# A change to a kernel

A Trainium2 kernel in raw Bass. Each change is traced through the code before it is run; then its result is given, and at the end why.

## The inputs

The reference program's inputs, by name, type and shape:

~~~text
L0_attn_x: float32 [4, 256, 256]
L0_attn_q_kernel: float32 [16, 256, 128]
L0_attn_kv_kernel: float32 [2, 8, 256, 128]
L0_attn_out_kernel: float32 [16, 128, 256]
L0_attn_q_norm_scale: float32 [128]
L0_attn_k_norm_scale: float32 [128]
L0_ffn_w_gate: float32 [256, 1024]
L0_ffn_w_up: float32 [256, 1024]
L0_ffn_w_down: float32 [1024, 256]
L1_attn_W_K: float32 [16, 128, 256]
L1_attn_W_Q: float32 [16, 128, 256]
L1_attn_W_V: float32 [16, 128, 256]
L1_attn_W_O: float32 [256, 2048]
L1_ffn_W1: float32 [1024, 256]
L1_ffn_W2: float32 [256, 1024]
L1_ffn_W3: float32 [1024, 256]
~~~

## The kernel

This version passes the check below. Parts that the changes do not touch are left out, as marked.

~~~python
from contextlib import ExitStack
import concourse.bass as bass
# ... lines 3 to 8 stand in the diff
P = 128
D = 256
NC = D // P
TOK = 1024
TILES = TOK // P
DH = 128
# ... lines 15 to 19 left out
ATTN_SCALE = 0.08838834764831845
# ... lines 21 to 23 left out
WA = (1024, 1536)
WA_FFN = 2048
WB = 512
WB_FFN = 1024
FIRST_SLOT, LOOP_FROM, LOOP_STEP, LOOPS, LAST_SLOT = -5, 11, 16, 3, 70
FIRST_TAIL = UNITS - 8 + 7
TAIL_SLOT = UNITS - 4
# ... lines 31 to 36 stand in the diff
    return it is not None or 0 <= c < UNITS
def need(eng, sem, it, c, per=1):
    if it is not None:
        eng.wait_ge(sem, it * (LOOP_STEP * per) + max(c, 1))
    elif c > 0:
        eng.wait_ge(sem, c)
def need_pairs(eng, sem, it, c, per_pair):
    if it is not None:
        eng.wait_ge(sem, it * (2 * per_pair) + c)
    elif c > 0:
        eng.wait_ge(sem, c)
def in_parts(L, it, m):
    return it is not None or FIRST_SPLIT[L] <= m < SPLIT_VALUES
def build(nc, x_in, wa, wax, wb, wdown0, w2t, consts, scales, out):
    with ExitStack() as ctx:
        def sb(name, shape, dt=F32):
            return ctx.enter_context(nc.sbuf_tensor(name, shape, dt))
        def sem(name):
            return ctx.enter_context(nc.semaphore(name))
        bank = [ctx.enter_context(nc.psum_tensor(f"bank{i}", [P, 512], F32)) for i in range(8)]
        S_BANK, PJ_BANK, TQ_BANK, PT_BANK, O_BANK, OP_BANK = 0, 2, 4, 5, 6, 7
# ... lines 58 to 61 left out
        a_w = [[sb(f"a_{part}{s}", [P, WA_FFN], F32R) for part in ("hi", "lo")] for s in range(2)]
        b_w = [[sb(f"b_{part}{s}", [P, WB_FFN], F32R) for part in ("hi", "lo")] for s in range(2)]
        with ExitStack() as whole:
# ... lines 65 to 69 left out
            v = sb1("v", [P, 2, TILES, 2 * DH])
# ... lines 71 to 84 left out
        def q_part(part, hh):
            return q_parts[:, 2 * hh + part, :]
        def k_part(part, hh, half):
            return ((k_gate[:, 0, :], k_gate[:, 1, :]), (k_last[:, 0, :], k_last[:, 1, :]),
                    (k_raw0[:, :], k_raw1[:, :]), (k_v[:, 0, :], k_v[:, 1, :]))[2 * hh + part][half]
        def v_plain(L, slot, t):
            return v[:, slot, t // 2 if L == 1 and slot == 0 else t, :]
        enc = [sb("enc_hi", [P, 2, TOK], F32R), sb("enc_lo", [P, 2, TOK], F32R)]
# ... lines 93 to 98 stand in the diff
        sumsq = sb("sumsq", [P, 2, 3])
        meansq = sb("meansq", [P, 2, 3])
        rms_r = sb("rms_r", [P, TILES, 3])
        cst = sb("cst", [P, 1536])
        scl = sb("scl", [P, 4, DH])
# ... lines 104 to 106 left out
        sin_c = cst[:, 512:768].rearrange("p (i d) -> p i d", i=2)
# ... lines 108 to 129 left out
        with ExitStack() as first_layer:
# ... lines 131 to 134 left out
            cos_t = sb0("cos_t", [P, 2, 3, DH])
            sin_t = sb0("sin_t", [P, 2, 3, DH])
        v_early = sb("v_early", [P, 2, 2, 512], F32R)
        turned = [turned0, sb("turned1", [P, 2, 2, 256], F32R)]
        def v_part(L, part, slot, e):
            if L == 0:
                return b_w[slot][part][:, WB + e * DH:WB + (e + 1) * DH]
            if e < 2:
# ... lines 143 to 149 stand in the diff
        s_sin, s_cos, s_second = (sem(n) for n in ("sin_made", "cos_made", "second_head_tables"))
        ln = {n: sem("ln_" + n) for n in ("stats", "mv", "ve", "r", "xn", "turned", "hi", "lo")}
        names = ("scores", "max", "exp", "rinv", "pt", "ptev", "pv", "ehi", "elo", "op", "opadd0", "opadd",
                 "proj", "vproj", "qkev", "vev", "sq", "ms", "rp", "rot", "radd", "roped", "tq", "tqev",
                 "a0hi", "a0", "ahi", "a", "bhi", "b", "ptlo", "vlo", "qklo")
        at = [{n: sem(f"L{L}_{n}") for n in names} for L in range(2)]
        raw_as = [[sem(f"L{L}_raw_a{s}") for s in range(2)] for L in range(2)]
        raw_bs = [[sem(f"L{L}_raw_b{s}") for s in range(2)] for L in range(2)]
        fnames = ("whi", "w", "gate", "up", "silu", "h", "abs", "cmp", "hs", "hi", "lo", "whi2", "w2", "down", "xadd")
# ... lines 159 to 164 stand in the diff
            late = [[(f"x{s}", s, main + c, c) for c in range(0, rest, 512)] for s in range(2)]
            first = [("a9", 1, c, c) for c in range(0, main, 512)]
            ps = first + late[1] if f == 0 else late[0] + late[1] + first
            if f == 1:
# ... lines 169 to 172 left out
        def pieces_until(f, last):
            return max(i + 1 for i, p in enumerate(pieces[f]) if p[0] == last)
# ... lines 175 to 180 left out
        def ln_dve_bn(dve, st, t):
            nc.vector.bn_stats(ln_stats[:, t % 4, :], x[:, t, :]).then_inc(ln["stats"], 1)
        def ln_dve_aggr(dve, st, t):
            dve.wait_ge(ln["stats"], 8 * st + t + 1)
            nc.vector.bn_aggr(ln_mv[:, t, :], ln_stats[:, t % 4, :]).then_inc(ln["mv"], 1)
        def ln_dve_ve(dve, st, t):
            dve.wait_ge(ln["mv"], 8 * st + t + 1)
            nc.vector.tensor_scalar(ln_ve[:, t:t + 1], ln_mv[:, t, 1:2], LN_EPS, None, ALU.add).then_inc(ln["ve"], 1)
        def ln_dve_stats(dve, st, *tiles):
            for step in (ln_dve_bn, ln_dve_aggr, ln_dve_ve):
# ... lines 191 to 199 stand in the diff
        def ln_pool_two(pool, st, t):
            pool.wait_ge(ln["ve"], 8 * st + t + 2)
            nc.gpsimd.tensor_tensor(ln_r[:, t:t + 2], ln_ve[:, t:t + 2], neg_half[:, 0:2], ALU.pow).then_inc(ln["r"], 2)
        def ln_pool(pool, st, t):
            i = 8 * st + t
            pool.wait_ge(ln["ve"], i + 1)
            nc.gpsimd.tensor_tensor(ln_r[:, t:t + 1], ln_ve[:, t:t + 1], neg_half[:, 0:1], ALU.pow).then_inc(ln["r"], 1)
        def ln_dve_scale(dve, st, t):
            i = 8 * st + t
            dve.wait_ge(ln["r"], i + 1)
            if i >= 4:
                dve.wait_ge(ln["turned"], i - 3)
            nc.vector.tensor_scalar(xn[:, t % 4, :], x[:, t, :], ln_mv[:, t, 0:1], ln_r[:, t:t + 1],
                                    ALU.subtract, ALU.mult).then_inc(ln["xn"], 1)
        def ln_pe(pe, st, t, bk):
            i = 8 * st + t
            pe.wait_ge(ln["xn"], i + 1)
            for c in range(NC):
                mm = pe.transpose(bank[bk][:, c * P:(c + 1) * P], xn[:, t % 4, c * P:(c + 1) * P], ident)
            mm.then_inc(ln["turned"], 1)
        def ln_act(act, st, t, bk):
            i = 8 * st + t
            act.wait_ge(ln["turned"], i + 1)
            src = bank[bk][:, 0:D].rearrange("p (c t) -> p c t", c=NC)
            nc.scalar.copy(xT[0][:, :, t * P:(t + 1) * P], src).then_inc(ln["hi"], 1)
        def ln_dve_lo(dve, st, t, bk):
            i = 8 * st + t
            dve.wait_ge(ln["hi"], i + 1)
            src = bank[bk][:, 0:D].rearrange("p (c t) -> p c t", c=NC)
            nc.vector.tensor_tensor(xT[1][:, :, t * P:(t + 1) * P], src, xT[0][:, :, t * P:(t + 1) * P].bitcast(F32),
                                    ALU.subtract).then_inc(ln["lo"], 1)
# ... lines 231 to 234 left out
        def pe_scores1(pe, it, c, b, hh):
            s, ps = at[1], bank[S_BANK + c % 2]
            q, k, ts = 2 * hh, 2 * hh + 1, slice(b * P, (b + 1) * P)
            pe.matmul(ps[:, 0:128], qk1[:, 0, q, ts], qk1[:, 0, k, ts], start=True, stop=True)
            if it is not None or c >= SPLIT_SCORES:
                k0 = b % 2 * D
                for i, (l, r) in enumerate(PASSES):
# ... lines 242 to 246 left out
        def pe_scores(pe, L, it, c):
            s = at[L]
            if live(it, c):
# ... lines 250 to 255 left out
                else:
                    need(pe, s["qkev"], it, c - u + 4 * (b // 2) + 2 * hh + 2)
                    if it is not None or c >= SPLIT_SCORES:
# ... lines 259 to 261 left out
                ps = bank[S_BANK + c % 2]
                t0 = b * D
                pe.matmul(ps[:, 0:128], qk[:, q, t0:t0 + 128], qk[:, k, t0:t0 + 128], start=True, stop=True)
                pe.matmul(ps[:, 128:384], qk[:, q, t0 + 128:t0 + 256], qk[:, k, t0:t0 + 256],
                          start=True, stop=True).then_inc(s["scores"], 1)
        def pe_output(pe, L, it, c):
            s = at[L]
            m = c - 6
            if live(it, m):
# ... lines 271 to 280 left out
                elif m == SECOND_OUTPUT_TQ:
# ... lines 282 to 284 left out
                elif m > SECOND_OUTPUT_FROM:
# ... lines 286 to 288 left out
                for h in range(2):
                    for i, (l, r) in enumerate(PASSES):
# ... lines 291 to 293 left out
        def pe_turn_probs(pe, L, it, c):
            s = at[L]
            m = c - 2
            if live(it, m):
                need(pe, s["exp"], it, 2 * m + 2, 2)
                need(pe, s["ptev"], it, m)
                if it is not None or m > FIRST_SPLIT[L]:
                    need(pe, s["ptlo"], it, (m if it is not None else min(m, SPLIT_VALUES)) - FIRST_SPLIT[L])
                for j in range(3):
                    mm = pe.transpose(bank[PT_BANK][:, j * P:(j + 1) * P], probs[:, m % 4, j * P:(j + 1) * P], ident)
                mm.then_inc(s["pt"], 1)
        def pe_values(pe, L, it, c):
            s = at[L]
            m = c - 3
            if live(it, m):
                u = m % 8
                b, hh = u // 2, u % 2
                vc = 0 if L == 0 else hh * DH
# ... lines 312 to 314 left out
                if in_parts(L, it, m):
                    need(pe, s["ptlo"], it, m + 1 - FIRST_SPLIT[L])
                    need_pairs(pe, s["vlo"], it, (m - hh + 2 - FIRST_SPLIT[L]) // 2, 4)
                    for i, (l, r) in enumerate(PASSES):
                        pe.matmul(bank[O_BANK][:, 0:256], v_part(L, l, m // 8 % 2, b)[:, vc:vc + DH], turned[L][:, r, m % 2, :],
                                  start=i == 0, stop=False, skip_group_check=True)
                else:
                    pe.matmul(bank[O_BANK][:, 0:256], v_plain(L, m // 8 % 2, 2 * b)[:, vc:vc + DH], probs_t[:, m % 2, 0:256],
                              start=True, stop=False, skip_group_check=True)
                pe.matmul(bank[O_BANK][:, 128:256], v_plain(L, m // 8 % 2, 2 * b + 1)[:, vc:vc + DH], probs_t[:, m % 2, 256:384],
                          start=False, stop=True, skip_group_check=True).then_inc(s["pv"], 1)
        def pe_turn_heads(pe, L, it, c):
            s = at[L]
            if L == 0:
                m = c + 3
                if live(it, m):
                    need(pe, s["roped"], it, m + 1)
                    need(pe, s["tqev"], it, m)
# ... lines 333 to 338 stand in the diff
                pe_turn_probs(pe, L, it, c)
                pe_output(pe, L, it, c)
                pe_values(pe, L, it, c)
                pe_scores(pe, L, it, c + 1)
                pe_turn_heads(pe, L, it, c)
                return
            if not (L == 1 and it is None and c < 2):
                pe_scores(pe, L, it, c)
            m = c + 5
            if live(it, m):
                t, slot = m % 8, (m // 8) % 2
                if t == 0:
                    if it is None and m == 0:
                        if L == 1:
                            pe.wait_ge(s["a0"], 4)
                    else:
                        need_pairs(pe, s["a"], it, 4 * (m // 8), 4)
                if it is None and m < 8 and (L == 1 or m >= 2):
                    ready = m + 1 if L == 0 else 4 * (m // 4 + 1)
                    pe.wait_ge(ln["lo"], 16 * L + ready)
                ps = bank[PJ_BANK + m % 2]
                if L == 0:
                    need(pe, s["rot"], it, m - 1)
                    if m % 2 == 0 and (it is not None or m - 2 >= FIRST_SPLIT[0]):
                        need_pairs(pe, s["vlo"], it, (m - FIRST_SPLIT[0]) // 2, 4)
                    order = [(g, p) for g in range(NC) for p in PASSES]
                    if it is None and m < 2:
# ... lines 366 to 374 stand in the diff
                else:
                    half, w = t // 4, t % 4
                    need(pe, s["qkev"], it, m - 1)
                    if it is not None or m - 2 >= SPLIT_SCORES:
                        need(pe, s["qklo"], it, m - 1 - SPLIT_SCORES)
                    for i, (g, (l, r)) in enumerate([(g, p) for g in range(NC) for p in PASSES]):
# ... lines 381 to 386 stand in the diff
                if live(it, m):
                    t, slot = m % 8, (m // 8) % 2
                    if it is None and m < 8:
                        pe.wait_ge(ln["lo"], 16 + 4 * (m // 4 + 1))
                    need(pe, s["vev"], it, m)
                    need_pairs(pe, s["vlo"], it, (m + 1) // 2, 4)
                    for i, (g, (l, r)) in enumerate([(g, p) for g in range(NC) for p in PASSES]):
# ... lines 394 to 401 left out
        def act_turned(act, L, it, m):
            s = at[L]
            if live(it, m):
                need(act, s["pt"], it, m + 1)
                need(act, s["pv"], it, m - 1)
                if in_parts(L, it, m):
                    nc.scalar.copy(turned[L][:, 0, m % 2, :], bank[PT_BANK][:, 0:256])
                    nc.scalar.copy(probs_t[:, m % 2, 256:384], bank[PT_BANK][:, 256:384]).then_inc(s["ptev"], 1)
                else:
                    nc.scalar.copy(probs_t[:, m % 2, :], bank[PT_BANK][:, 0:384]).then_inc(s["ptev"], 1)
        def act_slot(act, L, it, c):
# ... lines 413 to 416 left out
            if live(it, m):
# ... lines 418 to 421 left out
                nc.scalar.copy(enc[0][:, hh, b * D:(b + 1) * D], bank[O_BANK][:, 0:D]).then_inc(s["ehi"], 1)
            m = c + 4
            if live(it, m):
                t = m % 8
                need(act, s["proj"], it, m + 1)
                if L == 0:
                    need(act, s["ms"], it, m - 1)
                    for a in range(3):
                        nc.scalar.activation(gate[:, m % 2, a * DH:(a + 1) * DH], bank[PJ_BANK + m % 2][:, a * DH:(a + 1) * DH], ACT.Square,
                                             accum_out=sumsq[:, m % 2, a:a + 1]).then_inc(s["sq"], 1)
                    need(act, s["pv"], it, m - t % 2 - 14)
                    if t % 2 == 0 and (it is not None or m >= FIRST_SPLIT[0]):
                        nc.scalar.copy(v_part(0, 0, m // 8 % 2, t // 2), bank[PJ_BANK + m % 2][:, 384:512])
                    nc.scalar.copy(v[:, m // 8 % 2, t, 0:DH], bank[PJ_BANK + m % 2][:, 384:512]).then_inc(s["vev"], 1)
                else:
                    half, w = t // 4, t % 4
                    need(act, s["scores"], it, m - t + 4 * half - 4)
                    if it is None and m == 0:
# ... lines 440 to 442 left out
                    if it is None and m < SPLIT_SCORES:
                        nc.scalar.copy(dst, src).then_inc(s["qkev"], 1)
                    else:
                        nc.scalar.copy(dst[:, 0, :, :], src[:, 0, :, :])
                        if w % 2 == 0:
                            hi = q_part(0, w // 2)[:, half * D:(half + 1) * D].rearrange("p (b d) -> p b d", b=2)
                            nc.scalar.copy(hi, src[:, 1, :, :]).then_inc(s["qkev"], 1)
                        else:
                            nc.scalar.copy(k_part(0, w // 2, half), bank[PJ_BANK + m % 2][:, :]).then_inc(s["qkev"], 1)
                    if it is None and m == 3:
                        ln_act(act, 2, 6, LN2_BANK[6])
                        ln_act(act, 2, 7, LN2_BANK[7])
                    need(act, s["vproj"], it, m + 1)
                    need(act, s["pv"], it, m - t % 2 - 14)
                    if it is None and m == 0:
                        act.wait_ge(ff[0]["cmp"], 12)
                    elif it is None and m == 8:
                        act.wait_ge(ff[0]["down"], 12)
                    src = bank[TQ_BANK][:, 0:D]
                    if t % 2 == 0 and m // 8 % 2 == 0:
                        nc.scalar.copy(v_part(1, 0, m // 8 % 2, t // 2), src).then_inc(s["vev"], 1)
                    else:
                        if t % 2 == 0:
                            nc.scalar.copy(v_part(1, 0, m // 8 % 2, t // 2), src)
                        nc.scalar.copy(v_plain(1, m // 8 % 2, t), src).then_inc(s["vev"], 1)
# ... lines 468 to 525 left out
        def dve_maxima(dve, L, it, c):
            s = at[L]
            if live(it, c):
                b, hh = c % 8 // 2, c % 2
                for r, (c0, c1) in enumerate(((0, 128), (128, 384))):
                    scale = rms_r[:, 2 * b + r, hh:hh + 1] if L == 0 else -float(DH) ** -0.5
                    nc.vector.tensor_tensor_reduce(out=scores[:, c % 2, c0:c1], in0=bank[S_BANK + c % 2][:, c0:c1],
                                                   in1=mask[L][:, c0:c1], scale=scale, scalar=HIGH, op0=ALU.add, op1=ALU.min,
                                                   accum_out=negmax[:, c % 2, r:r + 1]).then_inc(s["max"], 1)
        def dve_slot(dve, L, it, c):
# ... lines 536 to 554 left out
            if live(it, m):
                t = m % 8
                if L == 1 and (it is not None or m >= SPLIT_SCORES):
                    need(dve, s["qkev"], it, m + 1)
                    half, w = t // 4, t % 4
                    if w % 2 == 0:
                        cs = slice(half * D, (half + 1) * D)
                        parts = [q_part(i, w // 2)[:, cs].rearrange("p (b d) -> p b d", b=2) for i in range(2)]
# ... lines 563 to 571 left out
                if L == 0:
# ... lines 573 to 575 left out
                    nc.vector.tensor_tensor(rot_a[:, m % 2, :], ps[:, 0:384],
                                            cos_t[:, t % 2, :, :].rearrange("p a d -> p (a d)"), ALU.mult)
                    need(dve, s["sq"], it, 3 * m + 3, 3)
                    need(dve, s["rp"], it, m - 1)
                    nc.vector.tensor_scalar(meansq[:, m % 2, :], sumsq[:, m % 2, :], 1.0 / DH, RMS_EPS,
                                            ALU.mult, ALU.add).then_inc(s["ms"], 1)
                    need(dve, s["radd"], it, m - 1)
                    nc.vector.tensor_tensor(
                        rot_b[:, m % 2, :].rearrange("p (a h d) -> p a h d", a=3, h=2),
                        ps[:, 0:384].rearrange("p (a h d) -> p a h d", a=3, h=2)[:, :, ::-1, :],
                        sin_t[:, t % 2, :, :].rearrange("p a (h d) -> p a h d", h=2), ALU.mult).then_inc(s["rot"], 1)
                    if t % 2 == 0 and (it is not None or m >= FIRST_SPLIT[0]):
                        nc.vector.tensor_tensor(v_part(0, 1, m // 8 % 2, t // 2), ps[:, 384:512],
                                                v_part(0, 0, m // 8 % 2, t // 2).bitcast(F32), ALU.subtract).then_inc(s["vlo"], 1)
        def split(hi, lo, src, eng, s_hi, wait, s_lo):
            nc.gpsimd.tensor_tensor(hi, src, zero[:, 0:1].broadcast_to(list(src.shape)), ALU.add).then_inc(s_hi, 1)
            wait()
            nc.gpsimd.tensor_tensor(lo, src, hi.bitcast(F32), ALU.subtract).then_inc(s_lo, 1)
        def pool_slot(pool, L, it, c):
            s = at[L]
            if L == 0:
                m = c + 3
                if live(it, m):
# ... lines 599 to 607 left out
                    nc.gpsimd.tensor_tensor(rot_a[:, m % 2, 256:384], rot_a[:, m % 2, 256:384],
                                            rms_r[:, t, 2:3].broadcast_to([P, DH]), ALU.mult).then_inc(s["roped"], 1)
            m = c + 5
            second = L == 1 and it is None and -2 <= c < 2
            if second or (it is not None or 8 <= m < 64) and m % 2 == 0:
                pair, part = (1, c + 2) if second else (m // 8 + 1, m % 8 // 2)
                w, slot = WA[L] // 4, pair % 2
                if part == 0:
                    need_pairs(pool, raw_as[L][slot], it, 16 * (pair // 2 + 1), 8)
                    need(pool, s["proj"], it, 8 * (pair - 1))
                    if L == 1:
                        need(pool, s["vproj"], it, 8 * (pair - 1))
                    if L == 1 and it is None and pair == 1:
                        pool.wait_ge(ff[0]["up"], 16)
                cs = slice(part * w, (part + 1) * w)
                done = 4 * (pair - 1) + part + 1
# ... lines 624 to 631 stand in the diff
                    need(pool, s["op"], it, 8 * (pair - 1))
                cs = slice(part * w, (part + 1) * w)
                done = 4 * pair + part + 1
                split(b_w[slot][0][:, cs], b_w[slot][1][:, cs], raw_b[:, slot, cs], pool, s["bhi"],
                      lambda: need_pairs(pool, s["bhi"], it, done, 4), s["b"])
# ... lines 637 to 646 left out
        def pe_gate_up(pe, f, k, tiles=range(4)):
# ... lines 648 to 650 left out
            for j in tiles:
                i = 4 * k + j
                r = i % 3
                if j == 0:
                    pe.wait_ge(ln["lo"], base + 4 * (th + 1))
# ... lines 656 to 671 left out
                elif i == 0:
# ... lines 673 to 675 left out
                elif i == 1:
                    pe.wait_ge(L["rot" if f == 0 else "qkev"], UNITS)
                else:
                    pe.wait_ge(L["ptev"], UNITS)
                    pe.wait_ge(ln["lo"], base + 4)
                    if f == 0:
                        pe.wait_ge(L["opadd"], UNITS - 1)
                for up in range(2):
                    ps = bank[2 * r + up]
                    for q, (g, (l, rr)) in enumerate([(g, p) for g in range(NC) for p in PASSES]):
# ... lines 686 to 690 left out
                if i < len(turns):
                    for tile in turns[i]:
                        if tile == 4:
                            pe.wait_ge(L["elo"], UNITS)
                        elif tile == 5:
                            pe.wait_ge(L["opadd"], UNITS)
                        else:
                            pe.wait_ge(ln["lo"], base + tile - 1)
                        ln_pe(pe, 2 * f + 1, tile, 6 + tile % 2)
        def pe_gate_up_part(pe, half):
            s, cs = ff[0], slice(half * D, (half + 1) * D)
            pe.wait_ge(ln["lo"], 8 + 2 * (half + 1))
            for up in range(2):
                for q, (g, (l, rr)) in enumerate([(g, p) for g in range(NC) for p in PASSES]):
                    c0 = g * HID + up * 512
                    mm = pe.matmul(bank[up][:, cs], a_w[0][l][:, c0:c0 + P], xT[rr][:, g, cs], start=q == 0, stop=q == 5)
                if half == 1:
                    mm.then_inc(s["up" if up else "gate"], 1)
        def pe_drain0(pe):
            L = at[0]
            for t in range(4):
# ... lines 712 to 720 left out
                elif t >= 2:
                    pe.wait_ge(ln["lo"], 8 + t - 1)
# ... lines 723 to 731 left out
        def pe_down(pe, f, k, tiles=range(4)):
            s, L = ff[f], at[f]
            t = k % 2
            for tt in tiles:
                d = 4 * k + tt
                if tt == 0:
# ... lines 738 to 741 left out
                    else:
                        pe.wait_ge(s["hi"], 4 * k + 4)
                        pe.wait_ge(s["lo"], 4 * k + 4)
                        if k < 2:
                            need_pieces(pe, f, f"b{t}")
                if d < 2:
                    pe.wait_ge(ln["lo"], 16 * f + 16)
# ... lines 749 to 771 left out
        def pe_last_down1(pe):
# ... lines 773 to 775 left out
            for j in range(4):
                pe.wait_ge(s["hi"], 12 + j + 1)
                pe.wait_ge(s["lo"], 12 + j + 1)
# ... lines 779 to 819 left out
        def act_ln_gate(act, f):
            st = 2 * f + 1
# ... lines 822 to 849 left out
        def act_hi(act, k, tiles=range(4)):
# ... lines 851 to 854 left out
            for j in tiles:
                act.wait_ge(ff[1]["h"], 4 * k + j + 1)
                nc.scalar.copy(encf[0][:, j, :], hid[:, k % 2, j, :]).then_inc(ff[1]["hi"], 1)
# ... lines 858 to 901 left out
        def dve_hidden(dve, f, i):
# ... lines 903 to 910 left out
            if k >= 2 and f == 1:
                dve.wait_ge(s["hi"], 4 * k - 8 + j + 1)
                dve.wait_ge(s["lo"], 4 * k - 8 + j + 1)
            nc.vector.tensor_tensor(hidden(f, k, j), bank[2 * (i % 3) + 1][:, :], gate[:, i % 2, :],
                                    ALU.mult).then_inc(s["h"], 1)
        def dve_ln_hidden(dve, f):
            st = 2 * f + 1
# ... lines 918 to 926 left out
        def dve_drain0(dve):
# ... lines 928 to 930 left out
            def lo(t):
# ... lines 932 to 980 left out
        s_sum, s_vote = sem("beaten_sums"), sem("votes")
# ... lines 982 to 989 left out
        def dve_count(dve, k, step):
            if step == 0:
                dve.wait_ge(ff[0]["cmp"], 3 * k + 3)
                nc.vector.tensor_scalar(flags2[:, 6:8, :], flags2[:, 4:6, :], -1.0, 257.0, ALU.mult, ALU.add).then_inc(s_sum, 1)
# ... lines 994 to 999 left out
        def dve_keep(dve, k, half):
# ... lines 1001 to 1003 left out
            nc.vector.scalar_tensor_tensor(out=h, in0=votes[:, j:j + 2, :], scalar=1.5, in1=h, op0=(ALU.is_ge, ALU.is_lt)[half],
                                           op1=ALU.mult).then_inc(ff[0]["hs"], 2)
        def act_piece(act, n):
            hi, _, source = piece_views(act, 0, n)
            nc.scalar.copy(hi, source).then_inc(ff[0]["whi2"], 1)
        def dve_piece(dve, n):
            hi, lo, source = piece_views(dve, 0, n)
            dve.wait_ge(ff[0]["whi2"], n - POOL_PIECES + 1)
            nc.vector.tensor_tensor(lo, source, hi.bitcast(F32), ALU.subtract).then_inc(ff[0]["w2"], 1)
        A0 = WA[1] // 4
        def act_next_a(act):
            act.wait_ge(raw_as[1][0], 16)
            act.wait_ge(ff[0]["up"], 12)
            for part in range(4):
                cs = slice(part * A0, (part + 1) * A0)
                nc.scalar.copy(a_w[0][0][:, cs], raw_a[:, 0, cs]).then_inc(at[1]["a0hi"], 1)
        def dve_next_a(dve, *parts):
            for part in parts:
                cs = slice(part * A0, (part + 1) * A0)
                dve.wait_ge(at[1]["a0hi"], part + 1)
                nc.vector.tensor_tensor(a_w[0][1][:, cs], raw_a[:, 0, cs], a_w[0][0][:, cs].bitcast(F32),
                                        ALU.subtract).then_inc(at[1]["a0"], 1)
# ... lines 1026 to 1064 left out
        def dve_ffn1_lo(dve, k, tiles=range(4)):
            s = ff[1]
            for j in tiles:
                dve.wait_ge(s["hi"], 4 * k + j + 1)
                nc.vector.tensor_tensor(encf[1][:, j, :], hid[:, k % 2, j, :], encf[0][:, j, :].bitcast(F32),
                                        ALU.subtract).then_inc(s["lo"], 1)
# ... lines 1071 to 1087 left out
        def piece_views(eng, f, n):
# ... lines 1089 to 1095 left out
            elif what == "a9":
                eng.wait_ge(raw_as[f][1], 16 * 5)
# ... lines 1098 to 1108 left out
        def pool_piece(pool, f, n):
            hi, lo, source = piece_views(pool, f, n)
            split(hi, lo, source, pool, ff[f]["whi"], lambda: pool.wait_ge(ff[f]["whi"], n + 1), ff[f]["w"])
        def pool_piece_lo(pool, f, n):
            hi, lo, source = piece_views(pool, f, n)
            pool.wait_ge(ff[f]["whi"], n + 1)
            nc.gpsimd.tensor_tensor(lo, source, hi.bitcast(F32), ALU.subtract).then_inc(ff[f]["w"], 1)
        def late_tile(part, j):
            return part.rearrange("p (u c) -> p u c", u=2)[:, :, j * P:(j + 1) * P]
        def act_late_hi(act, j):
            act.wait_ge(s_late, 32)
            src = late_tile(hid_last[:, 0:2, :].rearrange("p j t -> p (j t)"), j)
            nc.scalar.copy(late_tile(a_w[0][0][:, HID:2 * HID], j), src).then_inc(s_late_hi, 1)
# ... lines 1122 to 1126 left out
        def act_piece_hi(act, f, n):
            hi, _, source = piece_views(act, f, n)
            nc.scalar.copy(hi, source).then_inc(ff[f]["whi"], 1)
        def pool_tail(pool, f):
            def tail(t):
                if f == 0 and t == -1:
                    pool_late_lo(pool, 0)
                if t >= 0:
                    ln_pool(pool, 2 * f + 1, t)
            return tail
        def pool_drain0(pool):
            for t in range(1, 8):
                if t < 4:
                    pool.wait_ge(ln["xn"], 8 + t)
                    pool_late_lo(pool, t)
                elif t in (5, 6):
                    pool.wait_ge(ln["xn"], 8 + t)
# ... lines 1144 to 1151 stand in the diff
                    ln_pool(nc.gpsimd, 2, t)
            if c == 5:
                nc.gpsimd.wait_ge(s_w2, 16)
                nc.gpsimd.wait_ge(ff[0]["hs"], 16)
            if 5 <= c <= 10:
# ... lines 1157 to 1163 left out
                nc.gpsimd.tensor_tensor(b[:, :, n % 2, :], a[:, :, 0, :], a[:, :, 1, :],
                                        (ALU.add, ALU.subtract)[n % 2]).then_inc(s_bf, 1)
            if 9 <= c <= 10:
                pool_piece(nc.gpsimd, 1, c - 9)
        block = ctx.enter_context(nc.Block())
# ... lines 1169 to 1176 stand in the diff
                    slot = pair % 2
                    if L == 1 and it is None and pair < 2:
                        if pair == 1:
                            need_pieces(sp, 0, "a9")
                    if it is None and pair == 2:
                        sp.wait_ge(s["a0"], 1 if L == 0 else 4)
                    else:
                        need_pairs(sp, s["a"], it, 4 * (pair - 2), 4)
                    n = pair if it is None else it * 2 + pair
                    if not (L == 0 and it is None and pair == 0):
                        sp.dma_start(raw_a[:, slot, 0:WA[L]], wa[L][n]).then_inc(raw_as[L][slot], 16)
                def load_b(it, pair):
                    slot = pair % 2
                    n = pair if it is None else it * 2 + pair
                    if L == 1 and it is None and pair < 2:
                        sp.wait_ge(ff[0]["down"], 12 + 4 * pair)
                    if it is not None or pair < PAIRS:
                        need_pairs(sp, s["b"], it, 4 * (pair - 1), 4)
                        sp.dma_start(raw_b[:, slot, 0:WB], wb[L][n]).then_inc(raw_bs[L][slot], 16)
                def load(it, pair):
                    load_a(it, pair)
                    load_b(it, pair)
# ... lines 1199 to 1206 left out
                def load_late():
                    late = (WA_FFN - WA[L]) // 512
                    for h in range(2):
                        sp.dma_start(hid_last[:, late * h:late * (h + 1), :].rearrange("p j t -> p (j t)"),
                                     wax[L][h]).then_inc(s_late, 16)
                if L == 1:
                    sp.wait_ge(ff[0]["down"], 16)
# ... lines 1214 to 1218 left out
                with sp.Fori(0, 2) as it:
                    load(it, 4)
                    load(it, 5)
                if L == 0:
                    sp.dma_start(w2_a[:, :, :].rearrange("p a d -> p (a d)"), w2t).then_inc(s_w2, 16)
                load(None, 8)
                load(None, 9)
                if L == 0:
                    for h in range(2):
                        sp.wait_ge(s["b"], 28 + 4 * h)
                        sp.dma_start(raw_b[:, h, :], wdown0[h]).then_inc(raw_bs[0][h], 16)
            o_v = out.rearrange("(t p) d -> p t d", p=P)
            sp.wait_ge(ff[1]["xadd"], 8)
            sp.dma_start(o_v[:, 0:4, :], x[:, 0:4, :]).then_inc(s_out, 16)
            for t in range(4, 8):
                sp.wait_ge(ff[1]["xadd"], 8 + t + 1)
                sp.dma_start(o_v[:, t, :], x[:, t, :]).then_inc(s_out, 16)
            sp.wait_ge(s_out, 5 * 16)
        @block.gpsimd
        def _(pool):
            nc.gpsimd.memset(zero[:, :], 0.0).then_inc(s_zero, 1)
# ... lines 1240 to 1251 stand in the diff
            pool_drain0(pool)
            for t in range(4):
                ln_pool(pool, 2, t)
            slots(pool, 1, pool_slot, pool_head, pool_tail(pool, 1))
            for n in range(2, 5):
                pool_piece_lo(pool, 1, n)
            for n in range(5, len(pieces[1])):
                if pieces[1][n][0] == "b1" and pieces[1][n - 1][0] == "b0":
                    pool.wait_ge(ff[1]["lo"], 4)
                pool_piece(pool, 1, n)
        QA = WA[0] // 4
        @block.scalar
        def _(act):
            act.dma_start(cst[:, 0:256], consts[:, 0:256]).then_inc(s_ident, 16)
            act.dma_start(raw_a[:, 0, 0:WA[0]], wa[0][0]).then_inc(raw_as[0][0], 16)
            act.dma_start(scl[:, :, :], scales).then_inc(s_scl, 16)
            act.dma_start(cst[:, 256:768], consts[:, 256:768]).then_inc(s_rope, 16)
            act.dma_start(cst[:, 768:1536], consts[:, 768:1536]).then_inc(s_mask, 16)
            act.wait_ge(raw_as[0][0], 16)
# ... lines 1271 to 1291 stand in the diff
                            ln_act(act, 2, t, LN2_BANK[t])
                def tail(t):
                    if 2 <= t < 6:
                        if t == 2:
# ... lines 1296 to 1298 left out
                        ln_act(act, 2 * L + 1, t - 2, PJ_BANK + t % 2)
# ... lines 1300 to 1302 left out
                        act_piece_hi(act, 1, t - 3)
                slots(act, L, act_slot, head, tail)
                if L == 0:
                    act_drain0(act)
# ... lines 1307 to 1330 stand in the diff
            dve.wait_ge(s_cos, 2)
            dve.wait_ge(s_second, 2)
            for L in range(2):
                def tail(t):
                    st, c = 2 * L + 1, t + FIRST_TAIL
                    if t < 0:
                        return
                    if t > 0:
# ... lines 1339 to 1341 left out
                        ln_dve_scale(dve, st, t - 1)
                    dve.wait_ge(at[L]["opadd"], UNITS - 8 + t + 1)
                    ln_dve_bn(dve, st, t)
                    if 2 <= t < 6:
                        ln_dve_lo(dve, st, t - 2, PJ_BANK + t % 2)
                    ln_dve_aggr(dve, st, t)
                    ln_dve_ve(dve, st, t)
                    if t == 1:
                        dve_rinv(dve, L, None, c)
                def head(c):
# ... lines 1352 to 1377 stand in the diff
                        dve_count(dve, 3, 1)
                        dve_keep(dve, 3, 0)
                    elif L == 1 and c == -3:
                        dve_keep(dve, 3, 1)
                    elif L == 1 and c == -2:
                        for t in range(4, 10):
                            if t < 8:
                                dve_xadd(dve, 0, 3, t - 4)
                                dve.wait_ge(ff[0]["xadd"], 8 + t + 1)
                                ln_dve_stats(dve, 2, t)
                            if 5 <= t < 9:
                                ln_dve_scale(dve, 2, t - 1)
                            if t >= 6:
                                ln_dve_lo(dve, 2, t - 2, LN2_BANK[t - 2])
                slots(dve, L, dve_slot, head, tail)
                if L == 0:
                    dve_drain0(dve)
# ... lines 1395 to 1411 stand in the diff
                        pe.wait_ge(ff[0]["xadd"], 13)
                        ln_pe(pe, 2, 4, LN2_BANK[4])
                        pe_last_down0(pe, 3)
                        pe.wait_ge(ff[0]["xadd"], 14)
                        ln_pe(pe, 2, 5, LN2_BANK[5])
                    elif L == 1 and c == -2:
                        pe.wait_ge(ln["lo"], 20)
                        ln_pe(pe, 2, 6, LN2_BANK[6])
                        pe_scores(pe, 1, None, 0)
                        pe.wait_ge(ln["lo"], 21)
                        ln_pe(pe, 2, 7, LN2_BANK[7])
                        pe.wait_ge(ff[0]["xadd"], 16)
                        pe_scores(pe, 1, None, 1)
                def tail(t):
                    if L == 1 and 1 <= t < 5:
                        pe_hadamard(pe, t - 1)
                    if 1 <= t < 5:
# ... lines 1429 to 1433 left out
                        elif t >= 3:
                            pe.wait_ge(ln["lo"], 8 * (2 * L + 1) + t - 2)
                        ln_pe(pe, 2 * L + 1, t - 1, PJ_BANK + (t - 1) % 2)
# ... lines 1437 to 1440 left out
def shape_constants(np):
# ... lines 1442 to 1452 left out
    frac = np.arange(0, DH, 2, dtype=np.float32) / np.float32(DH)
# ... lines 1454 to 1456 left out
    cos = np.concatenate([cos, cos], 1).reshape(2, P, DH).transpose(1, 0, 2).reshape(P, 2 * DH)
    sin = np.concatenate([-sin, sin], 1).reshape(2, P, DH).transpose(1, 0, 2).reshape(P, 2 * DH)
    return np.concatenate([ident, had, cos, sin, mask0, mask1], 1).astype(np.float32)
def kernel(**inputs):
# ... lines 1461 to 1478 left out
    wb0 = a["L0_attn_out_kernel"].reshape(PAIRS, 2, DH, D).transpose(0, 2, 1, 3).reshape(PAIRS, P, -1)
    wb1 = a["L1_attn_W_O"].T.reshape(PAIRS, 2, DH, D).transpose(0, 2, 1, 3).reshape(PAIRS, P, -1)
# ... lines 1481 to 1483 left out
    swap = np.roll(np.arange(DH), DH // 2)
    scales = np.broadcast_to(np.stack([sq, sk, sq[swap], sk[swap]])[None], (P, 4, DH))
# ... lines 1486 to 1497 left out
~~~

## The check

Each version is built for the chip and then run in the instruction-level simulator with its race detector on. The run must end, and the outputs must be finite and agree with the reference within bounds. A version can fail by a data race, a semaphore race, a deadlock, NaN or inf, wrong values, a read of memory that it has not written, or a refusal by the build. The simulator fills memory that was never written with NaN and refuses most reads of bytes that still belong to an earlier tile.

## Change 1, to the kernel above

~~~diff
--- before.py
+++ after.py
@@ -3,6 +3,7 @@
 from concourse import mybir
 F32 = mybir.dt.float32
 F32R = mybir.dt.float32r
+BF16 = mybir.dt.bfloat16
 U8, U16 = mybir.dt.uint8, mybir.dt.uint16
 ALU = mybir.AluOpType
 ACT = mybir.ActivationFunctionType
@@ -31,6 +32,8 @@
 SECOND_OUTPUT_FROM, SECOND_OUTPUT_TQ = UNITS - 10, UNITS - 6
 FIRST_SPLIT, SPLIT_VALUES = (8, 0), UNITS - 8
 SPLIT_SCORES = 8
+FIRST_B = (0, 1, 2, 4)
+WARM_UP = (11, 2, 3)
 HI_HI, HI_LO, LO_HI = (0, 0), (0, 1), (1, 0)
 PASSES = (HI_HI, HI_LO, LO_HI)
 def live(it, c):
@@ -93,6 +96,7 @@
         scores = sb("scores", [P, 2, 384])
         probs = sb("probs", [P, 4, 384])
         probs_t = sb("probs_t", [P, 2, 384])
+        blank = probs[:, 0, :].bitcast(BF16)
         negmax = sb("negmax", [P, 2, 2])
         rowsum = sb("rowsum", [P, 16, 2])
         rinv = sb("rinv", [P, 16, 2])
@@ -143,7 +147,7 @@
                 return v_early[:, slot, part, e * D:(e + 1) * D]
             return b_w[slot][part][:, WB + (e - 2) * D:WB + (e - 1) * D]
         w2_b = work[:, 0:8 * D].rearrange("p (a d) -> p a d", d=D)
-        s_x = [sem(f"x_loaded{i}") for i in range(4)]
+        s_x = [sem(f"x_loaded{i}") for i in range(5)]
         s_ident, s_rope, s_mask = sem("identity_loaded"), sem("rotation_loaded"), sem("masks_loaded")
         s_scl, s_w2 = sem("scales_loaded"), sem("w2_loaded")
         s_zero, s_half, s_scq = (sem(n) for n in ("zero_set", "half_set", "qscale_made"))
@@ -159,6 +163,7 @@
         ff = [{n: sem(f"F{f}_{n}") for n in fnames} for f in range(2)]
         s_late, s_late_hi, s_late_lo = (sem("late_columns_" + n) for n in ("loaded", "high", "low"))
         s_bf, s_hadmm, s_hadev = (sem(n) for n in ("butterfly", "had_product", "w2_made"))
+        s_blank = sem("blank_set")
         s_out = sem("stored")
         def ffn_pieces(f):
             rest, main = WA_FFN - WA[f], WA[f]
@@ -191,9 +196,12 @@
                 for t in tiles:
                     step(dve, st, t)
         def ln_dve_stats_two(dve, st, t):
-            for step in (ln_dve_bn, ln_dve_aggr):
-                for i in (t, t + 1):
-                    step(dve, st, i)
+            for i in (t, t + 1):
+                ln_dve_bn(dve, st, i)
+            ln_dve_aggr_two(dve, st, t)
+        def ln_dve_aggr_two(dve, st, t):
+            for i in (t, t + 1):
+                ln_dve_aggr(dve, st, i)
             dve.wait_ge(ln["mv"], 8 * st + t + 2)
             nc.vector.tensor_scalar(ln_ve[:, t:t + 2].unsqueeze(2), ln_mv[:, t:t + 2, 1:2], LN_EPS, None,
                                     ALU.add).then_inc(ln["ve"], 2)
@@ -333,6 +341,9 @@
                     for j in range(3):
                         mm = pe.transpose(bank[TQ_BANK][:, j * P:(j + 1) * P], rot_a[:, m % 2, j * P:(j + 1) * P], ident)
                     mm.then_inc(s["tq"], 1)
+        def pe_warm_up(pe, n):
+            for _ in range(n):
+                pe.matmul(bank[S_BANK][:, :], blank[:, 0:P], blank[:, 0:512], start=True, stop=True)
         def pe_slot(pe, L, it, c):
             s = at[L]
             if c >= TAIL_SLOT:
@@ -366,9 +377,12 @@
                         order = [(g, p) for p in PASSES for g in range(NC)]
                     for i, (g, (l, r)) in enumerate(order):
                         if it is None and m < 2 and g == 0:
-                            for part, sem in (((l, r) == HI_HI, s["a0hi"]), ((l, r) == HI_LO, s["a0"])):
-                                if part:
-                                    pe.wait_ge(sem, 1)
+                            if (l, r) == HI_HI:
+                                pe.wait_ge(s["a0hi"], 1)
+                            elif (l, r) == HI_LO:
+                                if m == 0:
+                                    pe_warm_up(pe, WARM_UP[2])
+                                pe.wait_ge(s["a0"], 1)
                             pe.wait_ge(ln["lo" if l else "hi"], m + 1)
                         mm = pe.matmul(ps[:, :], xT[l][:, g, t * P:(t + 1) * P], a_w[slot][r][:, g * 512:(g + 1) * 512],
                                        start=i == 0, stop=i == 5)
@@ -381,6 +395,10 @@
                         mm = pe.matmul(ps[:, :], a_w[slot][l][:, g * 768 + w * P:g * 768 + (w + 1) * P],
                                        xT[r][:, g, half * 512:(half + 1) * 512], start=i == 0, stop=i == 5)
                 mm.then_inc(s["proj"], 1)
+            if L == 0 and it is None and c in (-2, 0):
+                for t in (c + 6, c + 7):
+                    pe.wait_ge(ln["lo"], t - 1)
+                    ln_pe(pe, 0, t, 6 + t % 2)
             pe_output(pe, L, it, c)
             if L == 1:
                 m = c + 5
@@ -624,8 +642,9 @@
                 split(a_w[slot][0][:, cs], a_w[slot][1][:, cs], raw_a[:, slot, cs], pool, s["ahi"],
                       lambda: need_pairs(pool, s["ahi"], it, done, 4), s["a"])
             m = c - 6
-            if (it is not None or -8 <= m < 56) and m % 2 == 0:
-                pair, part = m // 8 + 1, m % 8 // 2
+            first = L == 0 and it is None and c < 6
+            if c in FIRST_B if first else (it is not None or -8 <= m < 56) and m % 2 == 0:
+                pair, part = (0, FIRST_B.index(c)) if first else (m // 8 + 1, m % 8 // 2)
                 w, slot = WB // 4, pair % 2
                 if part == 0:
                     need_pairs(pool, raw_bs[L][slot], it, 16 * (pair // 2 + 1), 8)
@@ -1144,8 +1163,8 @@
                     pool_piece_lo(pool, 0, t - 5)
                 ln_pool(pool, 1, t)
         def pool_head0(c):
-            if c in (-3, -2):
-                ln_pool_two(nc.gpsimd, 0, 10 + 2 * c)
+            if c in (-3, -1):
+                ln_pool_two(nc.gpsimd, 0, c + 7)
         def pool_head(c):
             if c == -3:
                 for t in range(4, 8):
@@ -1169,8 +1188,10 @@
         @block.sync
         def _(sp):
             x_v = x_in.rearrange("(t p) d -> p t d", p=P)
-            for i in range(4):
-                sp.dma_start(x[:, 2 * i:2 * i + 2, :], x_v[:, 2 * i:2 * i + 2, :]).then_inc(s_x[i], 16)
+            for i, (t0, t1) in enumerate(((0, 1), (1, 2), (2, 4), (4, 6), (6, 8))):
+                if i == 3:
+                    sp.wait_ge(raw_as[0][0], 16)
+                sp.dma_start(x[:, t0:t1, :], x_v[:, t0:t1, :]).then_inc(s_x[i], 16)
             for L in range(2):
                 s = at[L]
                 def load_a(it, pair):
@@ -1240,12 +1261,15 @@
             nc.gpsimd.memset(neg_half[:, :], -0.5).then_inc(s_half, 1)
             pool.wait_ge(s_zero, 1)
             pool.wait_ge(s_half, 1)
-            ln_pool_two(pool, 0, 0)
+            for t in range(2):
+                ln_pool(pool, 0, t)
+            pool.wait_ge(s_scq, 1)
             pool.wait_ge(s_rope, 16)
-            pool.wait_ge(s_scq, 1)
             for a in (0, 2):
                 nc.gpsimd.tensor_tensor(cos_t[:, :, a, :], cos_c, scl[:, a // 2, :].unsqueeze(1).broadcast_to([P, 2, DH]),
                                         ALU.mult).then_inc(s_cos, 1)
+                nc.gpsimd.tensor_tensor(sin_t[:, :, a, :], sin_c, scl[:, 2 + a // 2, :].unsqueeze(1).broadcast_to([P, 2, DH]),
+                                        ALU.mult).then_inc(s_sin, 1)
                 if a == 0:
                     ln_pool_two(pool, 0, 2)
             slots(pool, 0, pool_slot, pool_head0, pool_tail(pool, 0))
@@ -1271,21 +1295,19 @@
             nc.scalar.copy(a_w[0][0][:, 0:WA[0]], raw_a[:, 0, 0:WA[0]]).then_inc(at[0]["a0hi"], 1)
             for t in range(2):
                 ln_act(act, 0, t, 4 + t)
+            act.wait_ge(s_cos, 1)
+            nc.scalar.copy(cos_t[:, :, 1, :], cos_t[:, :, 0, :]).then_inc(s_second, 1)
             act.wait_ge(s_sin, 1)
             nc.scalar.copy(sin_t[:, :, 1, :], sin_t[:, :, 0, :]).then_inc(s_second, 1)
-            act.wait_ge(s_cos, 1)
-            nc.scalar.copy(cos_t[:, :, 1, :], cos_t[:, :, 0, :]).then_inc(s_second, 1)
             for L in range(2):
                 def head(c):
-                    if L == 0 and c == -4:
-                        for t in (2, 3):
-                            ln_act(act, 0, t, 4 + t)
-                    elif L == 0 and -2 <= c < 2:
-                        ln_act(act, 0, c + 6, 6 + c % 2)
-                    if L == 0 and -3 <= c < 1:
-                        if c == -3:
+                    if L == 0 and c in (-4, -2, 0):
+                        for t in (c + 6, c + 7):
+                            ln_act(act, 0, t, 6 + t % 2)
+                    if L == 0 and -2 <= c < 2:
+                        if c == -2:
                             act.wait_ge(raw_as[0][1], 16)
-                        cs = slice((c + 3) * QA, (c + 4) * QA)
+                        cs = slice((c + 2) * QA, (c + 3) * QA)
                         nc.scalar.copy(a_w[1][0][:, cs], raw_a[:, 1, cs]).then_inc(at[0]["ahi"], 1)
                     elif L == 1 and c == -2:
                         for t in (4, 5):
@@ -1307,24 +1329,23 @@
                 (act_ffn0, act_ffn1)[L](act)
         @block.vector
         def _(dve):
-            dve.wait_ge(s_x[0], 16)
-            ln_dve_stats_two(dve, 0, 0)
+            nc.vector.memset(probs[:, 0, :], 0.0).then_inc(s_blank, 1)
+            for t in range(2):
+                dve.wait_ge(s_x[t], 16)
+                ln_dve_stats(dve, 0, t)
             ln_dve_scale(dve, 0, 0)
+            dve.wait_ge(s_x[2], 16)
+            ln_dve_bn(dve, 0, 2)
             ln_dve_scale(dve, 0, 1)
+            dve.wait_ge(s_scl, 16)
+            nc.vector.tensor_scalar(scl[:, 0::2, :], scl[:, 0::2, :], -ATTN_SCALE, None, ALU.mult).then_inc(s_scq, 1)
+            ln_dve_bn(dve, 0, 3)
+            ln_dve_aggr_two(dve, 0, 2)
             dve.wait_ge(at[0]["a0hi"], 1)
             nc.vector.tensor_tensor(a_w[0][1][:, 0:WA[0]], raw_a[:, 0, 0:WA[0]], a_w[0][0][:, 0:WA[0]].bitcast(F32),
                                     ALU.subtract).then_inc(at[0]["a0"], 1)
             ln_dve_lo(dve, 0, 0, 4)
             ln_dve_lo(dve, 0, 1, 5)
-            dve.wait_ge(s_scl, 16)
-            nc.vector.tensor_scalar(scl[:, 0::2, :], scl[:, 0::2, :], -ATTN_SCALE, None, ALU.mult).then_inc(s_scq, 1)
-            dve.wait_ge(s_x[1], 16)
-            ln_dve_stats_two(dve, 0, 2)
-            dve.wait_ge(s_rope, 16)
-            dve.wait_ge(s_scq, 1)
-            for a in (0, 2):
-                nc.vector.tensor_tensor(sin_t[:, :, a, :], sin_c, scl[:, 2 + a // 2, :].unsqueeze(1).broadcast_to([P, 2, DH]),
-                                        ALU.mult).then_inc(s_sin, 1)
             ln_dve_scale(dve, 0, 2)
             ln_dve_scale(dve, 0, 3)
             dve.wait_ge(s_sin, 2)
@@ -1352,26 +1373,27 @@
                     if L == 0 and c == -4:
                         for t in (2, 3):
                             ln_dve_lo(dve, 0, t, 4 + t)
-                        dve.wait_ge(s_x[2], 16)
+                        dve.wait_ge(s_x[3], 16)
                         ln_dve_stats_two(dve, 0, 4)
                     elif L == 0 and c == -3:
                         ln_dve_scale(dve, 0, 4)
                         ln_dve_scale(dve, 0, 5)
-                        dve.wait_ge(s_x[3], 16)
+                    elif L == 0 and c == -2:
+                        ln_dve_lo(dve, 0, 4, 6)
+                        ln_dve_lo(dve, 0, 5, 7)
+                        dve.wait_ge(s_x[4], 16)
                         ln_dve_stats_two(dve, 0, 6)
-                        ln_dve_lo(dve, 0, 4, 6)
-                    elif L == 0 and -2 <= c < 2:
-                        if c < 0:
-                            ln_dve_scale(dve, 0, c + 8)
-                        if c == -2:
-                            ln_dve_lo(dve, 0, 5, 7)
-                        elif c >= 0:
-                            ln_dve_lo(dve, 0, c + 6, 6 + c % 2)
+                    elif L == 0 and c == -1:
+                        ln_dve_scale(dve, 0, 6)
+                        ln_dve_scale(dve, 0, 7)
+                    elif L == 0 and c == 0:
+                        ln_dve_lo(dve, 0, 6, 6)
+                        ln_dve_lo(dve, 0, 7, 7)
                     if L == 0 and c == -1:
                         dve.wait_ge(s_mask, 16)
-                    if L == 0 and -3 <= c < 1:
-                        cs = slice((c + 3) * QA, (c + 4) * QA)
-                        dve.wait_ge(at[0]["ahi"], c + 4)
+                    if L == 0 and -1 <= c < 3:
+                        cs = slice((c + 1) * QA, (c + 2) * QA)
+                        dve.wait_ge(at[0]["ahi"], c + 2)
                         nc.vector.tensor_tensor(a_w[1][1][:, cs], raw_a[:, 1, cs], a_w[1][0][:, cs].bitcast(F32),
                                                 ALU.subtract).then_inc(at[0]["a"], 1)
                     if L == 1 and c == -4:
@@ -1395,17 +1417,17 @@
                 (dve_ffn0, dve_ffn1)[L](dve)
         @block.tensor
         def _(pe):
+            pe.wait_ge(s_blank, 1)
+            pe_warm_up(pe, WARM_UP[0])
             pe.wait_ge(s_ident, 16)
-            for t in range(2):
-                ln_pe(pe, 0, t, 4 + t)
+            ln_pe(pe, 0, 0, 4)
+            pe_warm_up(pe, WARM_UP[1])
+            ln_pe(pe, 0, 1, 5)
             for L in range(2):
                 def head(c):
                     if L == 0 and c == -4:
                         for t in (2, 3):
                             ln_pe(pe, 0, t, 4 + t)
-                    elif L == 0 and -3 <= c < 1:
-                        pe.wait_ge(ln["lo"], c + 6)
-                        ln_pe(pe, 0, c + 7, 7 + c // 2 * 2 - c)
                     elif L == 1 and c == -3:
                         for tt in range(3):
                             pe_last_down0(pe, tt)
~~~

### Trace

1. The hunks, in order.
 - `BF16`, `FIRST_B`, `WARM_UP`: constants.
 - `blank`: bf16 view of `probs[:, 0, :]`.
 - `s_x`: five semaphores; `s_blank`: new.
 - `ln_dve_stats_two` split, giving `ln_dve_aggr_two`.
 - `pe_warm_up`: matmuls into bank 0.
 - Projection: waits rewritten, warm-up inside m = 0.
 - `pe_slot`: turns of tiles 4–7 (banks 6, 7) after the projection at c = -2 and 0.
 - Pool: first `wb` pair split at c = 0, 1, 2, 4.
 - `pool_head0`: tiles 6, 7 at c = -1.
 - SP: five x loads, a wait on `raw_as[0][0]`.
 - Pool prologue: two single `ln_pool` calls, both rotary tables.
 - ACT prologue and head; DVE prologue and head; PE prologue and head: reordered.

2. Operands of the warm-up. A slot of `probs` has 384 fp32, so 1536 bytes, 768 bf16 elements. `blank[:, 0:P]` and `blank[:, 0:512]` use the first 1024 bytes. The output is 512 fp32, one 2 KiB bank, matching the Trainium skill's page on PSUM. Who writes the bytes? `nc.vector.memset(probs[:, 0, :], 0.0)` covers all 1536 and increments `s_blank`, on which PE waits before the first warm-up. No NaN is read.

3. Can a later write of `probs` slot 0 overtake a warm-up read? The last warm-up is inside projection m = 0 at c = -5. The exponentials of unit 0 need `max`, which needs unit 0's scores, issued later on PE. The TensorE page says matmuls complete in program order, so the read is over. The same order protects bank 0, whose scores start with `start=True`. Closed.

4. Warm-up in the middle of projection 0. The open group is in `PJ_BANK` 2; the warm-up starts groups in bank 0. The zero region of a starting matmul is its own bank, so bank 2's bits remain. The rewritten waits still give `a0hi` for HI_HI, `a0` for HI_LO, and `ln["lo"]` for LO_HI.

5. x loads. Tiles (0), (1), (2,3), (4,5), (6,7) map to `s_x[0..4]`. DVE waits 0, 1, 2 in the prologue, 3 at c = -4, 4 at c = -2, each before the matching `bn`. SP's wait `raw_as[0][0]` ≥ 16 is met by ACT's own DMA, issued with no wait before it. The next increment of it, pair 2, is issued later by SP itself and after `a0`. No ambiguous wait.

6. Prologue counts. DVE: tile 0 gives stats 1, mv 1, ve 1; tile 1 gives 2, 2, 2. Pool's `ln_pool` needs ve 1 and 2, raising r to 1 and 2, which DVE's two scales need. Then bn 2, bn 3, aggregates waiting stats 3 and 4, mv 4, and ve rises by 2 to 4; Pool's `ln_pool_two(pool, 0, 2)` needs 4. Stats slots 0–3 are distinct. Matched.

7. Tables. Does Pool wait for a DVE step that waits for Pool? `s_scq` is raised after scale 1, which needs r = 2, given by Pool before it waits for `s_scq`. DVE does not need `s_sin` until after ve = 4. The scq instruction itself waits `s_scl`, so all four rows of `scl` are loaded when Pool reads rows 0, 2, 1, 3. `s_rope` covers `cos_c` and `sin_c`. Pool raises cos 1, sin 1, then 2, 2; ACT copies slot 1 after each first count, in the new order. DVE's removed waits go with the moved sin work; its final waits for 2, 2 and 2 remain.

8. LayerNorm tiles 4–7. PE at c = -2 does projection 3, then turns 4 and 5 after lo ≥ 3 and ≥ 4: tiles 2 and 3 have left banks 6 and 7. xn 5, 6 come from DVE's head c = -3. ACT's head c = -2 uses banks 6 and 7, and DVE's lo does too. At c = 0 lo ≥ 5, 6 guards tiles 6, 7 in the same banks. Pool's r for 6, 7 at c = -1 follows ve 8 from DVE's head c = -2. The projection waits lo ≥ m + 1: m = 4 and 5 are served by the c = -2 batch, m = 6 and 7 (c = 1, 2) by the c = 0 batch. Bank 6 is next written by `pe_values` at c = 3, after projection 7 waited lo ≥ 8.

9. Is there a cycle? DVE's head c = -2 waits for PE's slot c = -2, whose projection 3 needs `rot` ≥ 2, so unit 1. ACT handles m = c + 4, and Pool works at m = c + 3. If DVE also works at c + 4, unit 1 is in DVE slot -3, before the head. At c = 0, projection 5 needs rot 4, unit 3, in slot -1, also before. A DVE index of c + 3 would close a cycle; the line setting DVE's m is left out, as are ACT's `tqev` lines, needed by scores 0 before the turns at c = 0. The pipeline order PE, ACT/DVE, Pool points to c + 4.

10. Delayed split of the second `wa` block. ACT raises `ahi` 1–4 at c = -2..1, DVE raises `a` 1–4 at c = -1..2; projection 8 at c = 3 needs a ≥ 4, so it is served. Could Pool's increments at c = 3 mix in? Pool waits proj ≥ 8; projection 7 needs rot 6, unit 5, whose `sq` comes from ACT slot 1, after ACT's last `ahi`. For `a`, proj ≥ 8 alone does not order DVE's head c = 2. Yet before the split in that slot Pool multiplies `rot_a` for unit m = 6, produced by DVE no earlier than slot 2, after that head. Its wait is in left-out lines, but the data dependence is the same for every unit. No race shows.

11. `FIRST_B`. Parts 0–3 at c = 0, 1, 2, 4 replace c = -2, 0, 2, 4. The counts `done` are 1, 2, 3, 4, all by Pool. The first use is `pe_output` of unit 0 at c = 6. At c = 6, `first` is false and m = 0 begins pair 1. In the loop `it` is not None, so the old condition holds.

12. Weighing. Data and counts close at each printed line. The riskiest new access is the late turn of tiles 4–7 into banks 6 and 7, closed for reuse by `pe.wait_ge(ln["lo"], t - 1)` and for progress by the slot order of step 9, which rests partly on left-out indices. A deadlock there would be the first fault, though nothing printed shows it. The forecast is a pass.

Verdict before the run: it passes the check (chance of passing: 82 in 100).

### Result

The version failed with a semaphore race.

~~~text
SemaphoreRace: Pool (I-288) increments semaphore 151:L0_a from 4 to 5 and is not ordered after PE (I-5025)'s wait for it >= 4, which can be met by DVE (I-2880) (incremented it to 4) and also by this update: on hardware the wait may pass after either.
~~~

## Trying a fix

PE's wait for `L0_a` >= 4 is projection 8's, in slot c = 3. DVE's fourth increment now comes from its head at c = 2 instead of c = 0; `if L == 0 and -1 <= c < 3:` set this off. Pool's increment to 5 opens pair 2 in slot 3, behind `proj` >= 8 and, likely, `rot` of unit 6. Step 10 put that product after DVE's head. But layer 1's PE head c = -2 issues scores 1, which need projection 3 from slot -2, so `slots` likely runs a head after its slot. DVE's unit 6, likely in slot 2, then precedes the fourth increment. Pool is ordered after neither that increment nor PE's wait. A repair can order Pool behind count 4; a wait on Pool before part 0 keeps the new schedule.

~~~diff
--- before.py
+++ after.py
@@ -638,4 +638,6 @@
                     if L == 1 and it is None and pair == 1:
                         pool.wait_ge(ff[0]["up"], 16)
+                    if L == 0 and it is None and pair == 2:
+                        pool.wait_ge(s["a"], 4)
                 cs = slice(part * w, (part + 1) * w)
                 done = 4 * (pair - 1) + part + 1
~~~

Pool's increment to 5 now follows all four DVE increments, so neither PE's wait nor SP's wait for 4 before pair 3 can count it by mistake. `ahi` gains the same order, since DVE waited for 4 there. DVE's head at c = 2 needs only ACT's head at c = 1, so no cycle appears. The remaining risk is a second fault in the rearranged LayerNorm or warm-up that the first message hid. Chance of passing: 85 in 100.

The patched version passed the check.

The run confirms the order the wait adds and that no second fault follows in the check; it was not run on a chip. It cures the fault and keeps the later DVE schedule, but orders more than it must: Pool's whole first part waits, its `ahi` half included, though only its `a` increment needed it. Pool's wait for unit 6, DVE's slot for that unit and the order inside `slots` were inferred, since those lines are left out. The try's clause that DVE's head at c = 2 "needs only ACT's head at c = 1" leaves out the body of DVE's slot 2, which likely stands before that head in DVE's queue; that the run ended shows that no cycle forms. In the printed code no other counter shows the same slip.

## Why change 1 failed

An increment that a wait for at least a count did not count is safe if it is ordered after the wait, or after the increments that the wait counted. Before the change the second held: DVE's fourth increment was in head 0. Pool's wait for `proj` >= 8 follows projection 7, which waited for `rot` >= 6, and that count comes from unit 5, likely in DVE's slot 1, after that head in DVE's queue.

A chip could be harmed, though this was not run: three DVE increments plus Pool's one make 4, and PE could read the last quarter of `a_w[1][1]` before DVE writes it. The code shows this, since the count does not tell the producers apart.

The trace in hindsight. Step 10 asked the right question and closed it wrongly with "produced by DVE no earlier than slot 2, after that head". It assumed that head c runs before slot c. Its "No race shows" and step 12's "Data and counts close at each printed line" fall with it.

The printed code points the other way. PE's head -2 calls `pe_scores(pe, 1, None, 1)`, which needs qkev ≥ 4; with the head first, PE would wait on its own later projection 3. DVE's and ACT's printed calls pass `head` to `slots`; PE's call is left out, but likely has the same form.

Step 10's `ahi` sentence needs the same correction: ACT's slot 1 precedes head 1. Unit 6's `sq`, from ACT slot 2, still follows the last ACT increment of `ahi`. If Pool's left-out waits for unit 6 carry that order, that count does not fail the same way; in the patched version the wait for `a` orders it in any case. Step 9's conclusion about slots -3 and -1 is unaffected. Its sentence that a DVE index of c + 3 "would close a cycle" rests on the same wrong order: units 1 and 3 would then be in slots -2 and 0, whose bodies still precede heads -2 and 0.

To carry over. When increments of a shared counter are moved later, take the next engine's first increment of that counter and find what orders it after the last moved one, or else after each wait that must not count it. Establish from printed dependences whether a slot's head runs before or after its body.
